# PSUM banks shared out again (three product buffers, one transpose bank, one sum bank) and the embedding-turn schedule split into finer steps

A Trainium2 kernel in raw Bass, reviewed for correctness before it was run.

## The reference

~~~python
import numpy as np
import jax
import jax.numpy as jnp
def _softmax(x, axis=-1):
    return jax.nn.softmax(x, axis=axis)
def _gelu(x):
    return jax.nn.gelu(x, approximate=True)
def _silu(x):
    return jax.nn.silu(x)
def _sigmoid(x):
    return jax.nn.sigmoid(x)
def _layernorm(x, axis=-1, eps=1e-05):
    m = jnp.mean(x, axis=axis, keepdims=True)
    v = jnp.var(x, axis=axis, keepdims=True)
    return (x - m) / jnp.sqrt(v + eps)
def _scatter_add(tgt, idx, src, axis=0):
    return tgt.at[idx].add(src)
def _segment_sum(src, seg, n):
    return jax.ops.segment_sum(src, seg, n)
kernel_name = 'mk_dlrm_tower_d1_rec_r8_5889e6'
def setup_inputs(seed: int=0):
    np.random.seed(seed)
    _w = jnp.asarray
    def _rec_inputs():
        import jax
        import jax.numpy as jnp
        _tk = jax.random.key(seed)
        dense_ctx = jax.random.normal(jax.random.fold_in(_tk, 190), (512, 16), jnp.float32)
        ids = jnp.stack([jax.random.randint(jax.random.fold_in(_tk, 200 + f), (512,), 0, v, jnp.int32) for f, v in enumerate([1250, 1250, 12500, 1250, 12500, 1250, 12500, 1250, 1000, 12500, 125000, 1250, 1250, 12500, 12500, 125000, 1250, 1000, 1250, 125000, 1250, 1000, 1250, 12500, 1250, 1250, 1250, 1250, 1250, 1250, 1250, 1250])], axis=1)
        tbl_0 = 0.05 * jax.random.normal(jax.random.fold_in(_tk, 500 + 0), (1250, 64), jnp.float32)
        tbl_1 = 0.05 * jax.random.normal(jax.random.fold_in(_tk, 500 + 1), (1250, 64), jnp.float32)
        tbl_2 = 0.05 * jax.random.normal(jax.random.fold_in(_tk, 500 + 2), (12500, 64), jnp.float32)
        tbl_3 = 0.05 * jax.random.normal(jax.random.fold_in(_tk, 500 + 3), (1250, 64), jnp.float32)
        tbl_4 = 0.05 * jax.random.normal(jax.random.fold_in(_tk, 500 + 4), (12500, 64), jnp.float32)
        tbl_5 = 0.05 * jax.random.normal(jax.random.fold_in(_tk, 500 + 5), (1250, 64), jnp.float32)
        tbl_6 = 0.05 * jax.random.normal(jax.random.fold_in(_tk, 500 + 6), (12500, 64), jnp.float32)
        tbl_7 = 0.05 * jax.random.normal(jax.random.fold_in(_tk, 500 + 7), (1250, 64), jnp.float32)
        tbl_8 = 0.05 * jax.random.normal(jax.random.fold_in(_tk, 500 + 8), (1000, 64), jnp.float32)
        tbl_9 = 0.05 * jax.random.normal(jax.random.fold_in(_tk, 500 + 9), (12500, 64), jnp.float32)
        tbl_10 = 0.05 * jax.random.normal(jax.random.fold_in(_tk, 500 + 10), (125000, 64), jnp.float32)
        tbl_11 = 0.05 * jax.random.normal(jax.random.fold_in(_tk, 500 + 11), (1250, 64), jnp.float32)
        tbl_12 = 0.05 * jax.random.normal(jax.random.fold_in(_tk, 500 + 12), (1250, 64), jnp.float32)
        tbl_13 = 0.05 * jax.random.normal(jax.random.fold_in(_tk, 500 + 13), (12500, 64), jnp.float32)
        tbl_14 = 0.05 * jax.random.normal(jax.random.fold_in(_tk, 500 + 14), (12500, 64), jnp.float32)
        tbl_15 = 0.05 * jax.random.normal(jax.random.fold_in(_tk, 500 + 15), (125000, 64), jnp.float32)
        tbl_16 = 0.05 * jax.random.normal(jax.random.fold_in(_tk, 500 + 16), (1250, 64), jnp.float32)
        tbl_17 = 0.05 * jax.random.normal(jax.random.fold_in(_tk, 500 + 17), (1000, 64), jnp.float32)
        tbl_18 = 0.05 * jax.random.normal(jax.random.fold_in(_tk, 500 + 18), (1250, 64), jnp.float32)
        tbl_19 = 0.05 * jax.random.normal(jax.random.fold_in(_tk, 500 + 19), (125000, 64), jnp.float32)
        tbl_20 = 0.05 * jax.random.normal(jax.random.fold_in(_tk, 500 + 20), (1250, 64), jnp.float32)
        tbl_21 = 0.05 * jax.random.normal(jax.random.fold_in(_tk, 500 + 21), (1000, 64), jnp.float32)
        tbl_22 = 0.05 * jax.random.normal(jax.random.fold_in(_tk, 500 + 22), (1250, 64), jnp.float32)
        tbl_23 = 0.05 * jax.random.normal(jax.random.fold_in(_tk, 500 + 23), (12500, 64), jnp.float32)
        tbl_24 = 0.05 * jax.random.normal(jax.random.fold_in(_tk, 500 + 24), (1250, 64), jnp.float32)
        tbl_25 = 0.05 * jax.random.normal(jax.random.fold_in(_tk, 500 + 25), (1250, 64), jnp.float32)
        tbl_26 = 0.05 * jax.random.normal(jax.random.fold_in(_tk, 500 + 26), (1250, 64), jnp.float32)
        tbl_27 = 0.05 * jax.random.normal(jax.random.fold_in(_tk, 500 + 27), (1250, 64), jnp.float32)
        tbl_28 = 0.05 * jax.random.normal(jax.random.fold_in(_tk, 500 + 28), (1250, 64), jnp.float32)
        tbl_29 = 0.05 * jax.random.normal(jax.random.fold_in(_tk, 500 + 29), (1250, 64), jnp.float32)
        tbl_30 = 0.05 * jax.random.normal(jax.random.fold_in(_tk, 500 + 30), (1250, 64), jnp.float32)
        tbl_31 = 0.05 * jax.random.normal(jax.random.fold_in(_tk, 500 + 31), (1250, 64), jnp.float32)
        _rk = jax.random.fold_in(_tk, 7)
        W_top1 = 0.0606339 * jax.random.normal(jax.random.fold_in(_tk, 801), (272, 512), jnp.float32)
        W_top2 = 0.0441942 * jax.random.normal(jax.random.fold_in(_tk, 802), (512, 256), jnp.float32)
        W_top3 = 0.0625 * jax.random.normal(jax.random.fold_in(_tk, 803), (256, 1), jnp.float32)
        b_top1 = jnp.zeros((512,), jnp.float32)
        b_top2 = jnp.zeros((256,), jnp.float32)
        return (dense_ctx, ids, tbl_0, tbl_1, tbl_2, tbl_3, tbl_4, tbl_5, tbl_6, tbl_7, tbl_8, tbl_9, tbl_10, tbl_11, tbl_12, tbl_13, tbl_14, tbl_15, tbl_16, tbl_17, tbl_18, tbl_19, tbl_20, tbl_21, tbl_22, tbl_23, tbl_24, tbl_25, tbl_26, tbl_27, tbl_28, tbl_29, tbl_30, tbl_31, W_top1, b_top1, W_top2, b_top2, W_top3)
    dense_ctx, ids, tbl_0, tbl_1, tbl_2, tbl_3, tbl_4, tbl_5, tbl_6, tbl_7, tbl_8, tbl_9, tbl_10, tbl_11, tbl_12, tbl_13, tbl_14, tbl_15, tbl_16, tbl_17, tbl_18, tbl_19, tbl_20, tbl_21, tbl_22, tbl_23, tbl_24, tbl_25, tbl_26, tbl_27, tbl_28, tbl_29, tbl_30, tbl_31, W_top1, b_top1, W_top2, b_top2, W_top3 = _rec_inputs()
    def _L0_rec_setup():
        import jax, jax.numpy as jnp
        import numpy as np
        EMB_DIM = 64
        NUM_FIELDS = 32
        NUM_PAIRS = NUM_FIELDS * (NUM_FIELDS - 1) // 2
        D1 = 256
        BATCH = 256
        key = jax.random.key(seed)
        k1, k2, k3 = jax.random.split(key, 3)
        feat_emb = jax.random.normal(k1, (BATCH, NUM_FIELDS, EMB_DIM), dtype=jnp.float32)
        lim_k = float(np.sqrt(6.0 / (EMB_DIM + EMB_DIM)))
        kernel = jax.random.uniform(k2, (EMB_DIM, NUM_PAIRS, EMB_DIM), minval=-lim_k, maxval=lim_k, dtype=jnp.float32)
        lim_w = float(np.sqrt(6.0 / (NUM_PAIRS + D1)))
        W = jax.random.uniform(k3, (D1, NUM_PAIRS), minval=-lim_w, maxval=lim_w, dtype=jnp.float32)
        b = jnp.zeros((D1,), dtype=jnp.float32)
        return {'feat_emb': feat_emb, 'kernel': kernel, 'W': W, 'b': b}
    _L0_rec_all = _L0_rec_setup()
    _L0_rec_in = {k: v for k, v in _L0_rec_all.items() if k in ('kernel', 'W', 'b')}
    del _L0_rec_all
    return {'dense_ctx': dense_ctx, 'ids': ids, 'tbl_0': tbl_0, 'tbl_1': tbl_1, 'tbl_2': tbl_2, 'tbl_3': tbl_3, 'tbl_4': tbl_4, 'tbl_5': tbl_5, 'tbl_6': tbl_6, 'tbl_7': tbl_7, 'tbl_8': tbl_8, 'tbl_9': tbl_9, 'tbl_10': tbl_10, 'tbl_11': tbl_11, 'tbl_12': tbl_12, 'tbl_13': tbl_13, 'tbl_14': tbl_14, 'tbl_15': tbl_15, 'tbl_16': tbl_16, 'tbl_17': tbl_17, 'tbl_18': tbl_18, 'tbl_19': tbl_19, 'tbl_20': tbl_20, 'tbl_21': tbl_21, 'tbl_22': tbl_22, 'tbl_23': tbl_23, 'tbl_24': tbl_24, 'tbl_25': tbl_25, 'tbl_26': tbl_26, 'tbl_27': tbl_27, 'tbl_28': tbl_28, 'tbl_29': tbl_29, 'tbl_30': tbl_30, 'tbl_31': tbl_31, 'W_top1': W_top1, 'b_top1': b_top1, 'W_top2': W_top2, 'b_top2': b_top2, 'W_top3': W_top3, 'L0_rec_kernel': _L0_rec_in['kernel'], 'L0_rec_W': _L0_rec_in['W'], 'L0_rec_b': _L0_rec_in['b']}
def reference(dense_ctx, ids, tbl_0, tbl_1, tbl_2, tbl_3, tbl_4, tbl_5, tbl_6, tbl_7, tbl_8, tbl_9, tbl_10, tbl_11, tbl_12, tbl_13, tbl_14, tbl_15, tbl_16, tbl_17, tbl_18, tbl_19, tbl_20, tbl_21, tbl_22, tbl_23, tbl_24, tbl_25, tbl_26, tbl_27, tbl_28, tbl_29, tbl_30, tbl_31, W_top1, b_top1, W_top2, b_top2, W_top3, L0_rec_kernel, L0_rec_W, L0_rec_b):
    import jax
    import jax.numpy as jnp
    def _L0_rec_ref(feat_emb, kernel, W, b):
        import jax, jax.numpy as jnp
        import numpy as np
        EMB_DIM = 64
        NUM_FIELDS = 32
        NUM_PAIRS = NUM_FIELDS * (NUM_FIELDS - 1) // 2
        D1 = 256
        BATCH = 256
        num_fields = feat_emb.shape[1]
        rows, cols = np.triu_indices(num_fields, k=1)
        p = feat_emb[:, rows, :]
        q = feat_emb[:, cols, :]
        pij = jnp.einsum('bpe,dpe,bpd->bp', p, kernel, q)
        return pij @ W.T + b
    e = jnp.stack([tbl_0[ids[:, 0]], tbl_1[ids[:, 1]], tbl_2[ids[:, 2]], tbl_3[ids[:, 3]], tbl_4[ids[:, 4]], tbl_5[ids[:, 5]], tbl_6[ids[:, 6]], tbl_7[ids[:, 7]], tbl_8[ids[:, 8]], tbl_9[ids[:, 9]], tbl_10[ids[:, 10]], tbl_11[ids[:, 11]], tbl_12[ids[:, 12]], tbl_13[ids[:, 13]], tbl_14[ids[:, 14]], tbl_15[ids[:, 15]], tbl_16[ids[:, 16]], tbl_17[ids[:, 17]], tbl_18[ids[:, 18]], tbl_19[ids[:, 19]], tbl_20[ids[:, 20]], tbl_21[ids[:, 21]], tbl_22[ids[:, 22]], tbl_23[ids[:, 23]], tbl_24[ids[:, 24]], tbl_25[ids[:, 25]], tbl_26[ids[:, 26]], tbl_27[ids[:, 27]], tbl_28[ids[:, 28]], tbl_29[ids[:, 29]], tbl_30[ids[:, 30]], tbl_31[ids[:, 31]]], axis=1)
    z = _L0_rec_ref(e, L0_rec_kernel, L0_rec_W, L0_rec_b)
    z = z.reshape(z.shape[0], -1)
    h = jnp.concatenate([z, dense_ctx], axis=1)
    h = jnp.maximum(h @ W_top1 + b_top1, 0.0)
    h = jnp.maximum(h @ W_top2 + b_top2, 0.0)
    y = h @ W_top3
    return y
_drawn_inputs = setup_inputs
def setup_inputs(seed=0):
    import zlib
    import numpy as np
    out = dict(_drawn_inputs(seed))
    spreads = {'b_top1': (0.0, 0.1), 'b_top2': (0.0, 0.1), 'L0_rec_b': (0.0, 0.1)}
    factors = {'tbl_0': 3.544,
     'tbl_1': 3.084,
     'tbl_2': 3.098,
     'tbl_3': 3.146,
     'tbl_4': 3.324,
     'tbl_5': 3.166,
     'tbl_6': 3.274,
     'tbl_7': 3.158,
     'tbl_8': 3.543,
     'tbl_9': 3.114,
     'tbl_10': 3.307,
     'tbl_11': 3.13,
     'tbl_12': 3.101,
     'tbl_13': 3.432,
     'tbl_14': 3.234,
     'tbl_15': 3.398,
     'tbl_16': 3.589,
     'tbl_17': 3.242,
     'tbl_18': 3.342,
     'tbl_19': 3.062,
     'tbl_20': 3.251,
     'tbl_21': 3.523,
     'tbl_22': 3.643,
     'tbl_23': 2.97,
     'tbl_24': 3.563,
     'tbl_25': 3.021,
     'tbl_26': 3.108,
     'tbl_27': 3.375,
     'tbl_28': 3.229,
     'tbl_29': 3.384,
     'tbl_30': 3.373,
     'tbl_31': 3.405}
    for name, (base, spread) in spreads.items():
        noise = np.random.default_rng([zlib.crc32(name.encode()), seed]).standard_normal(out[name].shape)
        drawn = base * np.exp(spread * noise) if base else spread * noise
        out[name] = jnp.asarray(drawn.astype(out[name].dtype))
    for name, factor in factors.items():
        out[name] = (out[name] * factor).astype(out[name].dtype)
    return out
~~~

## The kernel before

This version passed the check below.

~~~python
from contextlib import ExitStack
import concourse.bass as bass
from concourse import mybir
F32 = mybir.dt.float32
F32R = mybir.dt.float32r
U32 = mybir.dt.uint32
ALU = mybir.AluOpType
ACT = mybir.ActivationFunctionType
P = 128
BATCH = 512
FIELDS = 32
EMB = 64
D1 = 256
CTX = 16
H1, H2 = 512, 256
BT = BATCH // P
CHUNKS = FIELDS // 2
TILES = [(c, i) for c in range(CHUNKS) for i in range(2 * c + 1)]
NT = len(TILES)
GROUPS = NT // 2
COLS = 4
SLOTS = 16
WIN = COLS * SLOTS
WINS = NT // WIN
KS = 8
SLICES = NT // KS
K_RAW = 2
K_RING = 9
E_RING = 3
G_RING = 4
PROD_RING = 4
def LEAD(chunk):
    return 4 if chunk < 12 else 10
def pair_index(i, j):
    return i * FIELDS - i * (i + 1) // 2 + (j - i - 1)
def last_group(c):
    return ((c + 1) ** 2 - 1) // 2
def plan():
    steps, slices, chunks = [], 0, 0
    for g in range(GROUPS):
        room = (2 * g - KS) // KS + K_RING
        while chunks < CHUNKS and chunks <= TILES[min(NT - 1, 2 * g + 1 + LEAD(chunks))][0]:
            while slices < min(SLICES, room, 2 + 3 * chunks):
                steps.append(("split", slices))
                slices += 1
            steps.append(("fields", chunks))
            chunks += 1
        while slices < SLICES and KS * slices <= 2 * g + 1 + KS:
            steps.append(("split", slices))
            slices += 1
        steps.append(("group", g))
        if g % 4 == 3 and slices < min(SLICES, room):
            steps.append(("split", slices))
            slices += 1
    return steps
def build(nc, ids, tables, kern, w_pairs, b_int, dense_t, w1, b1, w2, b2, w3, ident, selector, out):
    steps = plan()
    with ExitStack() as ctx:
        def sb(name, shape, dt=F32):
            return ctx.enter_context(nc.sbuf_tensor(name, shape, dt))
        def sem(name):
            return ctx.enter_context(nc.semaphore(name))
        ids_sb = sb("ids_sb", [P, BT, FIELDS], U32)
        gathered = sb("gathered", [P, G_RING, BT, 2 * EMB])
        parts = sb("parts", [P, 2, BT, 2, 2 * EMB])
        x_split = sb("x_split", [P, FIELDS, BATCH], F32R)
        partner = sb("partner", [P, E_RING, BATCH])
        k_raw = sb("k_raw", [P, K_RAW, KS * P])
        k_hi = sb("k_hi", [P, K_RING, KS, P], F32R)
        k_lo = sb("k_lo", [P, K_RING, KS, P], F32R)
        prod = sb("prod", [P, PROD_RING, 2, BATCH])
        pair_sums = sb("pair_sums", [P, WINS, BATCH])
        ident_sb = sb("ident_sb", [P, P])
        sel_sb = sb("sel_sb", [P, 2 * 32 - 2])
        w_pairs_sb = sb("w_pairs_sb", [P, WINS, D1])
        w1c_sb = sb("w1c_sb", [CTX, H1])
        w1_sb = gathered[:, 0:2].rearrange("p r t n -> p (r t n)").rearrange("p (k n) -> p k n", n=H1)
        w2_sb = gathered[:, 2:4].rearrange("p r t n -> p (r t n)").rearrange("p (k n) -> p k n", n=H2)
        w3_sb = sb("w3_sb", [P, H2 // P])
        dense_sb = sb("dense_sb", [CTX, BATCH])
        b_int_sb = sb("b_int_sb", [P, D1 // P])
        b1_sb = sb("b1_sb", [P, H1 // P])
        b2_sb = sb("b2_sb", [P, H2 // P])
        y_sb = sb("y_sb", [1, BATCH])
        h1_sb = prod[:, 0:2].rearrange("p a b n -> p (a b) n")
        z_sb, h2_sb = prod[:, 2], prod[:, 3]
        t_ps = ctx.enter_context(nc.psum_tensor("t_ps", [P, 2, 2, BATCH], F32))
        tp_ps = ctx.enter_context(nc.psum_tensor("tp_ps", [P, 2, BATCH], F32))
        sum_ps = ctx.enter_context(nc.psum_tensor("sum_ps", [P, 2, BATCH], F32))
        ids_in = sem("ids_in")
        ident_in = sem("ident_in")
        top_in = sem("top_in")
        late_in = sem("late_in")
        raw_in = [sem(f"raw_in{r}") for r in range(K_RAW)]
        rows_in = [sem(f"rows_in{r}") for r in range(G_RING)]
        k_rounded = sem("k_rounded")
        k_ready = sem("k_ready")
        turned = sem("turned")
        high_ready = sem("high_ready")
        low_ready = sem("low_ready")
        turned_kept = sem("turned_kept")
        t_ready = sem("t_ready")
        prod_ready = sem("prod_ready")
        prod_used = sem("prod_used")
        window_kept = sem("window_kept")
        z_done = sem("z_done")
        z_kept = sem("z_kept")
        h1_done = sem("h1_done")
        h1_kept_a = sem("h1_kept_a")
        h1_kept_v = sem("h1_kept_v")
        h2_done = sem("h2_done")
        h2_kept_a = sem("h2_kept_a")
        h2_kept_v = sem("h2_kept_v")
        y_done = sem("y_done")
        y_kept = sem("y_kept")
        stored = sem("stored")
        block = ctx.enter_context(nc.Block())
        TOP = [(w_pairs_sb[:], w_pairs), (w1c_sb[:], w1[D1:D1 + CTX]),
               (w3_sb[:], w3), (dense_sb[:], dense_t), (b_int_sb[:], b_int), (b1_sb[:], b1), (b2_sb[:], b2)]
        n_top = 16 * len(TOP)
        @block.sync
        def _(sp):
            sp.dma_start(ids_sb[:], ids.bitcast(U32).rearrange("(t p) f -> p t f", p=P)).then_inc(ids_in, 16)
            sp.dma_start(ident_sb[:], ident).then_inc(ident_in, 16)
            sp.dma_start(sel_sb[:], selector).then_inc(ident_in, 16)
            for s in range(SLICES):
                if s >= K_RAW:
                    sp.wait_ge(k_ready, s - K_RAW + 1)
                for half in range(2):
                    sp.dma_start(k_raw[half * EMB:(half + 1) * EMB, s % K_RAW, :],
                                 kern[:, s * KS * P:(s + 1) * KS * P]).then_inc(raw_in[s % K_RAW], 16)
                if s == K_RAW:
                    for dst, src in TOP:
                        sp.dma_start(dst, src).then_inc(top_in, 16)
            sp.wait_ge(turned, 3 * CHUNKS)
            sp.dma_start(w1_sb, w1[0:D1].rearrange("(k p) n -> p k n", p=P)).then_inc(late_in, 16)
            sp.dma_start(w2_sb, w2.rearrange("(k p) n -> p k n", p=P)).then_inc(late_in, 16)
            sp.wait_ge(y_kept, 1)
            sp.dma_start(out.rearrange("b a -> a b"), y_sb[:]).then_inc(stored, 16)
            sp.wait_ge(stored, 16)
        @block.gpsimd
        def _(pool):
            pool.wait_ge(ids_in, 16)
            for c in range(CHUNKS):
                if c >= G_RING:
                    pool.wait_ge(turned, 3 * (c - G_RING) + 3)
                for f in range(2):
                    for t in range(BT):
                        pool.indirect_dma_start(
                            gathered[:, c % G_RING, t, f * EMB:(f + 1) * EMB], None, tables[2 * c + f],
                            bass.IndirectOffsetOnAxis(ap=ids_sb[:, t, 2 * c + f:2 * c + f + 1], axis=0),
                        ).then_inc(rows_in[c % G_RING], 16)
        @block.tensor
        def _(pe):
            def turn_fields(c):
                if c == 0:
                    pe.wait_ge(ident_in, 32)
                pe.wait_ge(low_ready, c + 1)
                for u in range(3):
                    n = 3 * c + u
                    if n >= 2:
                        pe.wait_ge(turned_kept, n - 1)
                    for t in range(BT):
                        rows = parts[:, c % 2, t, u] if u < 2 else gathered[:, c % G_RING, t]
                        mm = pe.transpose(tp_ps[:, n % 2, t * P:(t + 1) * P], rows, ident_sb[:])
                    mm.then_inc(turned, 1)
            def products(g):
                if g >= 2:
                    pe.wait_ge(prod_ready, g - 1)
                for h in range(2):
                    t = 2 * g + h
                    c, i = TILES[t]
                    s, k = t // KS, t % KS
                    if t % KS == 0:
                        pe.wait_ge(k_ready, s + 1)
                    if i == 0 or (i == 1 and h == 0):
                        pe.wait_ge(turned_kept, 3 * c + 2)
                    pe.matmul(t_ps[:, g % 2, h, :], k_hi[:, s % K_RING, k, :], x_split[:, i, :], start=True, stop=False)
                    mm = pe.matmul(t_ps[:, g % 2, h, :], k_lo[:, s % K_RING, k, :], x_split[:, i, :],
                                   start=False, stop=True)
                mm.then_inc(t_ready, 1)
            def reduce(q):
                w, k = q // SLOTS, q % SLOTS
                pe.wait_ge(prod_ready, 2 * q + 2)
                if k == 0 and w >= 2:
                    pe.wait_ge(window_kept, w - 1)
                for j in range(COLS):
                    t = COLS * q + j
                    mm = pe.matmul(sum_ps[32 * j:32 * j + 32, w % 2, :], sel_sb[:, 30 - 2 * k:62 - 2 * k],
                                   prod[:, (t // 2) % PROD_RING, t % 2, :], start=(k == 0), stop=(k == SLOTS - 1),
                                   tile_position=(0, 32 * j))
                mm.then_inc(prod_used, 1)
            for kind, n in steps:
                if kind == "fields":
                    turn_fields(n)
                if kind == "group":
                    products(n)
                    if n % 2 == 1 and n >= 3:
                        reduce((n - 3) // 2)
            reduce(GROUPS // 2 - 1)
            pe.wait_ge(top_in, n_top)
            pe.wait_ge(window_kept, WINS)
            for m in range(D1 // P):
                for w in range(WINS):
                    mm = pe.matmul(t_ps[:, 0, m, :], w_pairs_sb[:, w, m * P:(m + 1) * P], pair_sums[:, w, :],
                                   start=(w == 0), stop=(w == WINS - 1))
                mm.then_inc(z_done, 1)
            pe.wait_ge(late_in, 32)
            h1_ps = [t_ps[:, 1, 0, :], t_ps[:, 1, 1, :], tp_ps[:, 0, :], tp_ps[:, 1, :]]
            for n in range(H1 // P):
                pe.matmul(h1_ps[n], w1c_sb[:, n * P:(n + 1) * P], dense_sb[:], start=True, stop=False)
                for m in range(2):
                    if n == 0:
                        pe.wait_ge(z_kept, m + 1)
                    mm = pe.matmul(h1_ps[n], w1_sb[:, m, n * P:(n + 1) * P], z_sb[:, m, :], start=False, stop=(m == 1))
                mm.then_inc(h1_done, 1)
            for n in range(H2 // P):
                for m in range(H1 // P):
                    if n == 0:
                        pe.wait_ge(h1_kept_a if m % 2 == 0 else h1_kept_v, m // 2 + 1)
                    mm = pe.matmul(sum_ps[:, n, :], w2_sb[:, m, n * P:(n + 1) * P], h1_sb[:, m, :],
                                   start=(m == 0), stop=(m == H1 // P - 1))
                mm.then_inc(h2_done, 1)
            for m in range(H2 // P):
                pe.wait_ge(h2_kept_a if m == 0 else h2_kept_v, 1)
                mm = pe.matmul(t_ps[0:1, 0, 0, :], w3_sb[:, m:m + 1], h2_sb[:, m, :], start=(m == 0),
                               stop=(m == H2 // P - 1))
            mm.then_inc(y_done, 1)
        @block.scalar
        def _(act):
            def keep_window(w):
                act.wait_ge(prod_used, SLOTS * (w + 1))
                act.copy(pair_sums[:, w, :], sum_ps[:, w % 2, :]).then_inc(window_kept, 1)
            for kind, n in steps:
                if kind == "split":
                    act.wait_ge(raw_in[n % K_RAW], 32 * (n // K_RAW + 1))
                    if n >= K_RING:
                        act.wait_ge(t_ready, (n - K_RING + 1) * KS // 2)
                    act.copy(k_hi[:, n % K_RING].rearrange("p k m -> p (k m)"), k_raw[:, n % K_RAW, :]).then_inc(k_rounded, 1)
                if kind == "fields":
                    act.wait_ge(rows_in[n % G_RING], 2 * BT * 16 * (n // G_RING + 1))
                    if n >= 2:
                        act.wait_ge(turned, 3 * (n - 2) + 2)
                    rows = gathered[:, n % G_RING].rearrange("p t (f e) -> p t f e", f=2)
                    act.copy(parts[:, n % 2, :, :, 0:EMB].bitcast(F32R), rows).then_inc(high_ready, 1)
                    for u in range(3):
                        act.wait_ge(turned, 3 * n + u + 1)
                        if u == 2 and n >= E_RING:
                            act.wait_ge(prod_ready, last_group(n - E_RING) + 1)
                        dst = x_split[:, 2 * n + u, :] if u < 2 else partner[:, n % E_RING, :]
                        act.copy(dst, tp_ps[:, (3 * n + u) % 2, :]).then_inc(turned_kept, 1)
                if kind == "group" and n % 2 == 1 and n >= 3 and (n - 3) // 2 % SLOTS == 3 and (n - 3) // 2 >= SLOTS:
                    keep_window((n - 3) // 2 // SLOTS - 1)
            keep_window(WINS - 1)
            act.wait_ge(top_in, n_top)
            for m in range(2):
                act.wait_ge(z_done, m + 1)
                act.activation(z_sb[:, m, :], t_ps[:, 0, m, :], ACT.Identity, bias=b_int_sb[:, m:m + 1]).then_inc(z_kept, 1)
            act.wait_ge(h1_done, 1)
            act.activation(h1_sb[:, 0, :], t_ps[:, 1, 0, :], ACT.Relu, bias=b1_sb[:, 0:1]).then_inc(h1_kept_a, 1)
            act.wait_ge(h1_done, 3)
            act.activation(h1_sb[:, 2, :], tp_ps[:, 0, :], ACT.Relu, bias=b1_sb[:, 2:3]).then_inc(h1_kept_a, 1)
            act.wait_ge(h2_done, 1)
            act.activation(h2_sb[:, 0, :], sum_ps[:, 0, :], ACT.Relu, bias=b2_sb[:, 0:1]).then_inc(h2_kept_a, 1)
            act.wait_ge(y_done, 1)
            act.copy(y_sb[:], t_ps[0:1, 0, 0, :]).then_inc(y_kept, 1)
        @block.vector
        def _(dve):
            for kind, n in steps:
                if kind == "split":
                    dve.wait_ge(k_rounded, n + 1)
                    hi = k_hi[:, n % K_RING].rearrange("p k m -> p (k m)")
                    lo = k_lo[:, n % K_RING].rearrange("p k m -> p (k m)")
                    dve.tensor_tensor(lo, k_raw[:, n % K_RAW, :], hi.bitcast(F32), ALU.subtract).then_inc(k_ready, 1)
                if kind == "fields":
                    dve.wait_ge(high_ready, n + 1)
                    rows = gathered[:, n % G_RING].rearrange("p t (f e) -> p t f e", f=2)
                    dve.tensor_tensor(parts[:, n % 2, :, :, EMB:], rows, parts[:, n % 2, :, :, 0:EMB],
                                      ALU.subtract).then_inc(low_ready, 1)
                if kind == "group":
                    c0, c1 = TILES[2 * n][0], TILES[2 * n + 1][0]
                    dve.wait_ge(t_ready, n + 1)
                    if n >= PROD_RING:
                        dve.wait_ge(prod_used, (n - PROD_RING) // 2 + 1)
                    dve.wait_ge(turned_kept, 3 * c1 + 3)
                    a, b = c0 % E_RING, c1 % E_RING
                    q = partner[:, a:a + 1, :].broadcast_to([P, 2, BATCH])
                    if b == a + 1:
                        q = partner[:, a:b + 1, :]
                    if b < a:
                        q = partner[:, ::-(E_RING - 1), :]
                    dve.tensor_tensor(prod[:, n % PROD_RING], t_ps[:, n % 2], q, ALU.mult).then_inc(prod_ready, 1)
            dve.wait_ge(top_in, n_top)
            dve.wait_ge(h1_done, 2)
            dve.tensor_scalar(h1_sb[:, 1, :], t_ps[:, 1, 1, :], b1_sb[:, 1:2], 0.0, ALU.add, ALU.max).then_inc(h1_kept_v, 1)
            dve.wait_ge(h1_done, 4)
            dve.tensor_scalar(h1_sb[:, 3, :], tp_ps[:, 1, :], b1_sb[:, 3:4], 0.0, ALU.add, ALU.max).then_inc(h1_kept_v, 1)
            dve.wait_ge(h2_done, 2)
            dve.tensor_scalar(h2_sb[:, 1, :], sum_ps[:, 1, :], b2_sb[:, 1:2], 0.0, ALU.add, ALU.max).then_inc(h2_kept_v, 1)
def kernel(**inputs):
    import numpy as np
    import concourse.bacc as bacc
    from concourse.bass_utils import run_bass_kernel_spmd
    kern = np.asarray(inputs["L0_rec_kernel"])
    w = np.asarray(inputs["L0_rec_W"])
    kern_tiles = np.zeros((EMB, NT, 2, EMB), kern.dtype)
    w_pairs = np.zeros((P, WINS, D1), w.dtype)
    for t, (c, i) in enumerate(TILES):
        for h in range(2):
            j = 2 * c + h
            if i < j:
                kern_tiles[:, t, h, :] = kern[:, pair_index(i, j), :].T
                q, k = t // COLS, t // COLS % SLOTS
                w_pairs[32 * (t % COLS) + 2 * k + h, q // SLOTS, :] = w[:, pair_index(i, j)]
    selector = np.zeros((P, 62), np.float32)
    selector[0:EMB, 30] = 1
    selector[EMB:P, 31] = 1
    arrays = {
        "ids": np.asarray(inputs["ids"]),
        **{f"tbl_{f}": np.asarray(inputs[f"tbl_{f}"]) for f in range(FIELDS)},
        "kern": kern_tiles.reshape(EMB, NT * P),
        "w_pairs": w_pairs,
        "b_int": np.asarray(inputs["L0_rec_b"]).reshape(-1, P).T,
        "dense_t": np.asarray(inputs["dense_ctx"]).T,
        "w1": np.asarray(inputs["W_top1"]),
        "b1": np.asarray(inputs["b_top1"]).reshape(-1, P).T,
        "w2": np.asarray(inputs["W_top2"]),
        "b2": np.asarray(inputs["b_top2"]).reshape(-1, P).T,
        "w3": np.asarray(inputs["W_top3"]).reshape(-1, P).T,
        "ident": np.eye(P, dtype=np.float32),
        "selector": selector,
    }
    nc = bacc.Bacc("TRN2", target_bir_lowering=False, num_devices=1)
    arrays = {f"in_{name}": np.ascontiguousarray(a) for name, a in arrays.items()}
    aps = {name[3:]: nc.dram_tensor(name, a.shape, mybir.dt.from_np(a.dtype), kind="ExternalInput").ap()
           for name, a in arrays.items()}
    tables = [aps.pop(f"tbl_{f}") for f in range(FIELDS)]
    out = nc.dram_tensor("out_y", (BATCH, 1), F32, kind="ExternalOutput").ap()
    build(nc, tables=tables, out=out, **aps)
    return run_bass_kernel_spmd(nc, [arrays], core_ids=[0]).results[0]["out_y"]
~~~

## The change

The change gives the pair-product matmuls a third two-bank PSUM buffer, so that TensorE can run further ahead of VectorE's multiply. The two banks for this come from making the transpose buffer and the window-sum buffer single. The step that prepared a chunk's fields is cut into one `parts` step and three `turn` steps, spread over the groups before the chunk is needed, so a transpose's evacuation overlaps with products. The tail layers move to the new bank layout.

~~~diff
--- before.py
+++ after.py
@@ -25,33 +25,42 @@
 KS = 8
 SLICES = NT // KS
 K_RAW = 2
 K_RING = 9
+T_RING = 3
+LEAD = 8
 E_RING = 3
 G_RING = 4
 PROD_RING = 4
-def LEAD(chunk):
-    return 4 if chunk < 12 else 10
 def pair_index(i, j):
     return i * FIELDS - i * (i + 1) // 2 + (j - i - 1)
 def last_group(c):
     return ((c + 1) ** 2 - 1) // 2
 def plan():
-    steps, slices, chunks = [], 0, 0
+    steps, slices = [], 0
+    fields = [("parts", 0, 0)] + [("turn", 0, u) for u in range(3)]
+    for c in range(1, CHUNKS):
+        fields += [("parts", c, 0)] + [("turn", c, u) for u in range(3)]
+    done = 0
     for g in range(GROUPS):
         room = (2 * g - KS) // KS + K_RING
-        while chunks < CHUNKS and chunks <= TILES[min(NT - 1, 2 * g + 1 + LEAD(chunks))][0]:
-            while slices < min(SLICES, room, 2 + 3 * chunks):
-                steps.append(("split", slices))
-                slices += 1
-            steps.append(("fields", chunks))
-            chunks += 1
+        while done < len(fields):
+            kind, c, u = fields[done]
+            at = c * c - (LEAD if kind == "parts" else LEAD - 2 - 2 * u)
+            if c * c > 2 * g + 1 and at > 2 * g + 1:
+                break
+            if kind == "parts":
+                while slices < min(SLICES, room, 2 + 3 * c):
+                    steps.append(("split", slices, 0))
+                    slices += 1
+            steps.append(fields[done])
+            done += 1
         while slices < SLICES and KS * slices <= 2 * g + 1 + KS:
-            steps.append(("split", slices))
+            steps.append(("split", slices, 0))
             slices += 1
-        steps.append(("group", g))
+        steps.append(("group", g, 0))
         if g % 4 == 3 and slices < min(SLICES, room):
-            steps.append(("split", slices))
+            steps.append(("split", slices, 0))
             slices += 1
     return steps
 def build(nc, ids, tables, kern, w_pairs, b_int, dense_t, w1, b1, w2, b2, w3, ident, selector, out):
     steps = plan()
@@ -83,11 +92,11 @@
         b2_sb = sb("b2_sb", [P, H2 // P])
         y_sb = sb("y_sb", [1, BATCH])
         h1_sb = prod[:, 0:2].rearrange("p a b n -> p (a b) n")
         z_sb, h2_sb = prod[:, 2], prod[:, 3]
-        t_ps = ctx.enter_context(nc.psum_tensor("t_ps", [P, 2, 2, BATCH], F32))
-        tp_ps = ctx.enter_context(nc.psum_tensor("tp_ps", [P, 2, BATCH], F32))
-        sum_ps = ctx.enter_context(nc.psum_tensor("sum_ps", [P, 2, BATCH], F32))
+        t_ps = ctx.enter_context(nc.psum_tensor("t_ps", [P, T_RING, 2, BATCH], F32))
+        tp_ps = ctx.enter_context(nc.psum_tensor("tp_ps", [P, BATCH], F32))
+        sum_ps = ctx.enter_context(nc.psum_tensor("sum_ps", [P, BATCH], F32))
         ids_in = sem("ids_in")
         ident_in = sem("ident_in")
         top_in = sem("top_in")
         late_in = sem("late_in")
@@ -151,49 +160,48 @@
                             bass.IndirectOffsetOnAxis(ap=ids_sb[:, t, 2 * c + f:2 * c + f + 1], axis=0),
                         ).then_inc(rows_in[c % G_RING], 16)
         @block.tensor
         def _(pe):
-            def turn_fields(c):
-                if c == 0:
+            def turn(c, u):
+                if c == 0 and u == 0:
                     pe.wait_ge(ident_in, 32)
-                pe.wait_ge(low_ready, c + 1)
-                for u in range(3):
-                    n = 3 * c + u
-                    if n >= 2:
-                        pe.wait_ge(turned_kept, n - 1)
-                    for t in range(BT):
-                        rows = parts[:, c % 2, t, u] if u < 2 else gathered[:, c % G_RING, t]
-                        mm = pe.transpose(tp_ps[:, n % 2, t * P:(t + 1) * P], rows, ident_sb[:])
-                    mm.then_inc(turned, 1)
+                if u == 0:
+                    pe.wait_ge(low_ready, c + 1)
+                if 3 * c + u >= 1:
+                    pe.wait_ge(turned_kept, 3 * c + u)
+                for t in range(BT):
+                    rows = parts[:, c % 2, t, u] if u < 2 else gathered[:, c % G_RING, t]
+                    mm = pe.transpose(tp_ps[:, t * P:(t + 1) * P], rows, ident_sb[:])
+                mm.then_inc(turned, 1)
             def products(g):
-                if g >= 2:
-                    pe.wait_ge(prod_ready, g - 1)
+                if g >= T_RING:
+                    pe.wait_ge(prod_ready, g - T_RING + 1)
                 for h in range(2):
                     t = 2 * g + h
                     c, i = TILES[t]
                     s, k = t // KS, t % KS
                     if t % KS == 0:
                         pe.wait_ge(k_ready, s + 1)
                     if i == 0 or (i == 1 and h == 0):
                         pe.wait_ge(turned_kept, 3 * c + 2)
-                    pe.matmul(t_ps[:, g % 2, h, :], k_hi[:, s % K_RING, k, :], x_split[:, i, :], start=True, stop=False)
-                    mm = pe.matmul(t_ps[:, g % 2, h, :], k_lo[:, s % K_RING, k, :], x_split[:, i, :],
+                    pe.matmul(t_ps[:, g % T_RING, h, :], k_hi[:, s % K_RING, k, :], x_split[:, i, :], start=True, stop=False)
+                    mm = pe.matmul(t_ps[:, g % T_RING, h, :], k_lo[:, s % K_RING, k, :], x_split[:, i, :],
                                    start=False, stop=True)
                 mm.then_inc(t_ready, 1)
             def reduce(q):
                 w, k = q // SLOTS, q % SLOTS
                 pe.wait_ge(prod_ready, 2 * q + 2)
-                if k == 0 and w >= 2:
-                    pe.wait_ge(window_kept, w - 1)
+                if k == 0 and w >= 1:
+                    pe.wait_ge(window_kept, w)
                 for j in range(COLS):
                     t = COLS * q + j
-                    mm = pe.matmul(sum_ps[32 * j:32 * j + 32, w % 2, :], sel_sb[:, 30 - 2 * k:62 - 2 * k],
+                    mm = pe.matmul(sum_ps[32 * j:32 * j + 32, :], sel_sb[:, 30 - 2 * k:62 - 2 * k],
                                    prod[:, (t // 2) % PROD_RING, t % 2, :], start=(k == 0), stop=(k == SLOTS - 1),
                                    tile_position=(0, 32 * j))
                 mm.then_inc(prod_used, 1)
-            for kind, n in steps:
-                if kind == "fields":
-                    turn_fields(n)
+            for kind, n, u in steps:
+                if kind == "turn":
+                    turn(n, u)
                 if kind == "group":
                     products(n)
                     if n % 2 == 1 and n >= 3:
                         reduce((n - 3) // 2)
@@ -205,21 +213,22 @@
                     mm = pe.matmul(t_ps[:, 0, m, :], w_pairs_sb[:, w, m * P:(m + 1) * P], pair_sums[:, w, :],
                                    start=(w == 0), stop=(w == WINS - 1))
                 mm.then_inc(z_done, 1)
             pe.wait_ge(late_in, 32)
-            h1_ps = [t_ps[:, 1, 0, :], t_ps[:, 1, 1, :], tp_ps[:, 0, :], tp_ps[:, 1, :]]
+            h1_ps = [t_ps[:, 1, 0, :], t_ps[:, 1, 1, :], t_ps[:, 2, 0, :], t_ps[:, 2, 1, :]]
             for n in range(H1 // P):
                 pe.matmul(h1_ps[n], w1c_sb[:, n * P:(n + 1) * P], dense_sb[:], start=True, stop=False)
                 for m in range(2):
                     if n == 0:
                         pe.wait_ge(z_kept, m + 1)
                     mm = pe.matmul(h1_ps[n], w1_sb[:, m, n * P:(n + 1) * P], z_sb[:, m, :], start=False, stop=(m == 1))
                 mm.then_inc(h1_done, 1)
+            h2_ps = [tp_ps[:], sum_ps[:]]
             for n in range(H2 // P):
                 for m in range(H1 // P):
                     if n == 0:
                         pe.wait_ge(h1_kept_a if m % 2 == 0 else h1_kept_v, m // 2 + 1)
-                    mm = pe.matmul(sum_ps[:, n, :], w2_sb[:, m, n * P:(n + 1) * P], h1_sb[:, m, :],
+                    mm = pe.matmul(h2_ps[n], w2_sb[:, m, n * P:(n + 1) * P], h1_sb[:, m, :],
                                    start=(m == 0), stop=(m == H1 // P - 1))
                 mm.then_inc(h2_done, 1)
             for m in range(H2 // P):
                 pe.wait_ge(h2_kept_a if m == 0 else h2_kept_v, 1)
@@ -229,51 +238,51 @@
         @block.scalar
         def _(act):
             def keep_window(w):
                 act.wait_ge(prod_used, SLOTS * (w + 1))
-                act.copy(pair_sums[:, w, :], sum_ps[:, w % 2, :]).then_inc(window_kept, 1)
-            for kind, n in steps:
+                act.copy(pair_sums[:, w, :], sum_ps[:]).then_inc(window_kept, 1)
+            for kind, n, u in steps:
                 if kind == "split":
                     act.wait_ge(raw_in[n % K_RAW], 32 * (n // K_RAW + 1))
                     if n >= K_RING:
                         act.wait_ge(t_ready, (n - K_RING + 1) * KS // 2)
                     act.copy(k_hi[:, n % K_RING].rearrange("p k m -> p (k m)"), k_raw[:, n % K_RAW, :]).then_inc(k_rounded, 1)
-                if kind == "fields":
+                if kind == "parts":
                     act.wait_ge(rows_in[n % G_RING], 2 * BT * 16 * (n // G_RING + 1))
                     if n >= 2:
                         act.wait_ge(turned, 3 * (n - 2) + 2)
                     rows = gathered[:, n % G_RING].rearrange("p t (f e) -> p t f e", f=2)
                     act.copy(parts[:, n % 2, :, :, 0:EMB].bitcast(F32R), rows).then_inc(high_ready, 1)
-                    for u in range(3):
-                        act.wait_ge(turned, 3 * n + u + 1)
-                        if u == 2 and n >= E_RING:
-                            act.wait_ge(prod_ready, last_group(n - E_RING) + 1)
-                        dst = x_split[:, 2 * n + u, :] if u < 2 else partner[:, n % E_RING, :]
-                        act.copy(dst, tp_ps[:, (3 * n + u) % 2, :]).then_inc(turned_kept, 1)
-                if kind == "group" and n % 2 == 1 and n >= 3 and (n - 3) // 2 % SLOTS == 3 and (n - 3) // 2 >= SLOTS:
-                    keep_window((n - 3) // 2 // SLOTS - 1)
+                if kind == "turn":
+                    act.wait_ge(turned, 3 * n + u + 1)
+                    if u == 2 and n >= E_RING:
+                        act.wait_ge(prod_ready, last_group(n - E_RING) + 1)
+                    dst = x_split[:, 2 * n + u, :] if u < 2 else partner[:, n % E_RING, :]
+                    act.copy(dst, tp_ps[:]).then_inc(turned_kept, 1)
+                if kind == "group" and n % 2 == 1 and n >= 3 and (n - 3) // 2 % SLOTS == SLOTS - 1:
+                    keep_window((n - 3) // 2 // SLOTS)
             keep_window(WINS - 1)
             act.wait_ge(top_in, n_top)
             for m in range(2):
                 act.wait_ge(z_done, m + 1)
                 act.activation(z_sb[:, m, :], t_ps[:, 0, m, :], ACT.Identity, bias=b_int_sb[:, m:m + 1]).then_inc(z_kept, 1)
             act.wait_ge(h1_done, 1)
             act.activation(h1_sb[:, 0, :], t_ps[:, 1, 0, :], ACT.Relu, bias=b1_sb[:, 0:1]).then_inc(h1_kept_a, 1)
             act.wait_ge(h1_done, 3)
-            act.activation(h1_sb[:, 2, :], tp_ps[:, 0, :], ACT.Relu, bias=b1_sb[:, 2:3]).then_inc(h1_kept_a, 1)
+            act.activation(h1_sb[:, 2, :], t_ps[:, 2, 0, :], ACT.Relu, bias=b1_sb[:, 2:3]).then_inc(h1_kept_a, 1)
             act.wait_ge(h2_done, 1)
-            act.activation(h2_sb[:, 0, :], sum_ps[:, 0, :], ACT.Relu, bias=b2_sb[:, 0:1]).then_inc(h2_kept_a, 1)
+            act.activation(h2_sb[:, 0, :], tp_ps[:], ACT.Relu, bias=b2_sb[:, 0:1]).then_inc(h2_kept_a, 1)
             act.wait_ge(y_done, 1)
             act.copy(y_sb[:], t_ps[0:1, 0, 0, :]).then_inc(y_kept, 1)
         @block.vector
         def _(dve):
-            for kind, n in steps:
+            for kind, n, u in steps:
                 if kind == "split":
                     dve.wait_ge(k_rounded, n + 1)
                     hi = k_hi[:, n % K_RING].rearrange("p k m -> p (k m)")
                     lo = k_lo[:, n % K_RING].rearrange("p k m -> p (k m)")
                     dve.tensor_tensor(lo, k_raw[:, n % K_RAW, :], hi.bitcast(F32), ALU.subtract).then_inc(k_ready, 1)
-                if kind == "fields":
+                if kind == "parts":
                     dve.wait_ge(high_ready, n + 1)
                     rows = gathered[:, n % G_RING].rearrange("p t (f e) -> p t f e", f=2)
                     dve.tensor_tensor(parts[:, n % 2, :, :, EMB:], rows, parts[:, n % 2, :, :, 0:EMB],
                                       ALU.subtract).then_inc(low_ready, 1)
@@ -288,16 +297,16 @@
                     if b == a + 1:
                         q = partner[:, a:b + 1, :]
                     if b < a:
                         q = partner[:, ::-(E_RING - 1), :]
-                    dve.tensor_tensor(prod[:, n % PROD_RING], t_ps[:, n % 2], q, ALU.mult).then_inc(prod_ready, 1)
+                    dve.tensor_tensor(prod[:, n % PROD_RING], t_ps[:, n % T_RING], q, ALU.mult).then_inc(prod_ready, 1)
             dve.wait_ge(top_in, n_top)
             dve.wait_ge(h1_done, 2)
             dve.tensor_scalar(h1_sb[:, 1, :], t_ps[:, 1, 1, :], b1_sb[:, 1:2], 0.0, ALU.add, ALU.max).then_inc(h1_kept_v, 1)
             dve.wait_ge(h1_done, 4)
-            dve.tensor_scalar(h1_sb[:, 3, :], tp_ps[:, 1, :], b1_sb[:, 3:4], 0.0, ALU.add, ALU.max).then_inc(h1_kept_v, 1)
+            dve.tensor_scalar(h1_sb[:, 3, :], t_ps[:, 2, 1, :], b1_sb[:, 3:4], 0.0, ALU.add, ALU.max).then_inc(h1_kept_v, 1)
             dve.wait_ge(h2_done, 2)
-            dve.tensor_scalar(h2_sb[:, 1, :], sum_ps[:, 1, :], b2_sb[:, 1:2], 0.0, ALU.add, ALU.max).then_inc(h2_kept_v, 1)
+            dve.tensor_scalar(h2_sb[:, 1, :], sum_ps[:], b2_sb[:, 1:2], 0.0, ALU.add, ALU.max).then_inc(h2_kept_v, 1)
 def kernel(**inputs):
     import numpy as np
     import concourse.bacc as bacc
     from concourse.bass_utils import run_bass_kernel_spmd
~~~

## The check

The check is the build for the chip, then a run in the instruction-level simulator with its race detector on. The run must end, and the outputs must be finite and agree with the reference within bounds. The ways it can end:

A. it passes
B. a data race: two accesses to the same memory (SBUF, PSUM or DRAM) that nothing orders, a PSUM bank conflict among them
C. a semaphore race: a wait that different increments can meet, or an increment or clear that is not ordered with a wait and can change what the wait sees
D. deadlock or hang: instructions wait on each other for ever, whether the build finds the cycle, the simulator stops, or the run times out
E. NaN or inf turns up in an output or on the way
F. wrong values: finite, but they differ from the reference by more than the check allows
G. a read of memory that was never written or still holds another tile's data, or an access out of bounds
H. the build refuses the kernel: no space, an operand or instruction that the hardware rules do not allow, or a check of the builder such as low-precision accumulation
I. the chip stops the program with an error

## The review, before the run

**PSUM space.** `t_ps` is [128, 3, 2, 512] fp32, or 12 KiB and six banks. `tp_ps` and `sum_ps` take one bank each. The total is the eight 2 KiB banks that the Trainium skill's "PSUM — Partial Sum Buffer" page gives per partition, and every matmul output stays in one bank.

**Product ring.** `products(g)` writes `t_ps[:, g % T_RING]` after `pe.wait_ge(prod_ready, g - T_RING + 1)`. That is g-2 increments, so groups 0..g-3 have been read. VectorE indexes with the same modulus after `t_ready` n+1. Safe.

**Single transpose bank.** Turn n=3c+u waits `turned_kept` ≥ n, so all earlier copies have completed. ScalarE copies after `turned` ≥ n+1. This is strict alternation over 48 turns.

**Single sum bank.** This place deserves the least trust, because the evacuation point had to move with it.
- `keep_window` now fires where (n-3)//2 % 16 == 15. With n odd from 3 to 127, q runs 0..62, so it fires at q=15, 31, 47 (n=33, 65, 97) for windows 0, 1, 2. The call after the loop takes window 3.
- It waits `prod_used` ≥ 16(w+1), which is met by `reduce(q)` in TensorE's same group step.
- `reduce(16)`, at group 35, waits `window_kept` ≥ 1. Windows 2 and 3 wait for 2 and 3.
- Overwrite and read are ordered both ways, so there is no bank conflict. The `start` at k=0 clears each of the four quadrants separately.

**Step order and deadlock.** Fields stay in the order parts c, turn c 0..2, parts c+1. They appear once 2g+1 reaches c²-8, c²-6, c²-4 and c²-2. The first tile of chunk c is c², so all four precede its group.
- Turn (n,2) waits `prod_ready` ≥ last_group(n-3)+1. For n=3 it needs group 0 and is placed before group 3. For n=4 it needs group 1 and is placed before group 7. For n=15 it needs group 84 and is placed before group 111.
- A split under `room` needs (n-8)·4 ≤ g-4 groups, already issued. The forced loop has 8n ≤ 2g+9, which is looser still.
- VectorE's `prod_used` wait is met by a reduce in step n-1 or n-2. `reduce` at step n needs VectorE's group n-2. `t_ready` is incremented before `reduce` runs.
- Every wait points to an earlier step, or to an earlier action in the same step. No cycle.

**Other rings.**
- `parts[:, n % 2]` is rewritten after `turned` ≥ 3(n-2)+2, when both reading transposes are done.
- `gathered` is refilled after the third turn of chunk c-4. That turn is behind `low_ready`, so VectorE and ScalarE have read it too.
- `partner`, `prod`, `k_raw` and the K ring keep their earlier guards. `x_split` is written once per field.

**Tail.**
- `reduce(63)` waits `prod_ready` ≥ 128, so all six `t_ps` banks are free for z and h1. The four h1 outputs use four different banks, and the readers use the same indices.
- TensorE never waits for `turned_kept` ≥ 48 before h2 writes `tp_ps`. VectorE does, through `3 * c1 + 3` in the chunk-15 groups, and its `prod_ready` carries that order to TensorE.
- `sum_ps` is free through `window_kept` ≥ 4. h2 is read from `tp_ps` by ScalarE after one `h2_done` and from `sum_ps` by VectorE after two.
- y overwrites `t_ps[0:1, 0, 0, :]` after `z_kept`.
- z, h1 and h2 alias `prod` only after `reduce(63)` has read it.

**Counts, shapes, numerics.** Each engine unpacks three-element steps and ignores the kinds it does not run. Totals are 48 turns, 128 groups, 64 reductions, 4 windows and 32 splits. Each semaphore's producers are unchanged. Operand values and accumulation order are the same as in the passing version, and each accumulation group begins with `start=True`. No SBUF tensor grew, and no new read precedes its write.

Chances: A 93%, B 2%, C 1%, D 2%, E 0.3%, F 0.7%, G 0.4%, H 0.5%, I 0.1%.

Forecast: A.

## The result

The version passed the check.

## Which parts matter

Each of these was run through the same check:

- the change without its part at lines 240 to 264 (from `if kind == "fields":`) of the kernel before: was refused by the build ("IndexError: too many indices for AP: access pattern is 2-dimensional, but 3 were indexed /   line 348, in kernel: build(nc, tables=tables, out=out, **aps) /   line 238, in build: @block.scalar")
- the change without its part at lines 269 to 299 (from `for kind, n in steps:`) of the kernel before: was refused by the build ("ValueError: too many values to unpack (expected 2) /   line 348, in kernel: build(nc, tables=tables, out=out, **aps) /   line 276, in build: @block.vector")

## Why

The version passed the build and the simulator run with the race detector on, and the outputs agreed with the reference. What follows is the reading of the code that explains this. The orderings were not varied in any run.

**The single sum bank.** `sum_ps` now holds one window at a time, so window w must be copied out before the first reduction of window w+1.
- TensorE enforces this with `if k == 0 and w >= 1: pe.wait_ge(window_kept, w)`. `reduce(q)` for q up to 62 runs in the step of group 2q+3 (`reduce(63)` follows the loop), so `reduce(16)` is in the step of group 35.
- ScalarE's copy of window 0 had to move earlier in its own program. The new test `% SLOTS == SLOTS - 1` first holds at q=15, the step of group 33, before group 35.
- The copy waits for `prod_used` ≥ 16, which `reduce(15)` supplies in TensorE's step 33. The same pattern gives groups 65 and 97, and window 3 is copied after the loop.

The slip here would be to keep the old place, q=19, which is group 41.
- TensorE would stop at `reduce(16)`, waiting for `window_kept` ≥ 1.
- For chunk 9, c² is 81, so its three turns are planned just before groups 37, 38 and 39.
- ScalarE would reach turn (9, 0) after group 36 and before its copy at group 41. There it would wait for `turned` ≥ 28, which TensorE only gives after step 35.
- The two engines would wait on each other (not run).

**The single transpose bank.** `pe.wait_ge(turned_kept, 3 * c + u)` makes turn n wait for all n earlier copies, and ScalarE's copy waits for `turned` ≥ n+1. With the old threshold of n-1, the transposes could write `tp_ps` while ScalarE still read the previous turn (not run).

**The third product buffer.** Index and threshold moved together: `t_ps[:, g % T_RING, h, :]` goes with `pe.wait_ge(prod_ready, g - T_RING + 1)`. That is g-2 increments, which covers group g-3, the last reader of the buffer. The looser wait over a ring of two would have raced (not run).

**Finer steps.** All three engines walk the same list, and the order within the fields is kept. Turn (n, 2) overwrites the partner of chunk n-3, and the group it waits for comes earlier in the list: group 0 against group 3 for n=3, and group 84 against group 111 for n=15.

**Tail.** h2 now writes `tp_ps`. No TensorE line waits for the 48th copy directly. VectorE's `dve.wait_ge(turned_kept, 3 * c1 + 3)` does so in the last chunk, and `reduce(63)` then waits for VectorE's `prod_ready` ≥ 128. The h1 outputs use four `t_ps` banks, and both reading engines name the same ones.

**What the left-out parts show.** Both trials were refused by the build.
- Without the ScalarE part, an access with three indices met a two-dimensional tensor. By reading, the old tail's `tp_ps[:, 0, :]` and `sum_ps[:, 0, :]` have that form.
- Without the VectorE part, the two-name loop met the three-element steps.

These runs show that the shape change must reach ScalarE's code and the tuple change VectorE's. They do not test the waits or the place of `keep_window`. They also do not show whether the kernel became faster.

## On a chip

The pass gives no time on a chip, so whether three product buffers with single transpose and sum banks run faster is open; nothing shown measures it. A PSUM overlap that the simulator did not see could end on a chip with an error status or wrong data, according to the Trainium skill's page "PSUM — Partial Sum Buffer"; the code's waits are what rules it out.

## The review in hindsight

The forecast was right. The deciding step was the trace of `keep_window`: the review counted that it "fires at q=15, 31, 47 (n=33, 65, 97)" and set this against `reduce(16)` at group 35. That closed the deadlock over the single sum bank, and its check of the `prod_used` and `window_kept` waits closed the race.

The review also found the indirect order behind the reuse of `tp_ps` by h2, where TensorE itself has no wait on the last copy.

One gap is small but real. The review says "the evacuation point had to move with it" and does not work out why. The planned turns of chunk 9, before groups 37 to 39, show that the old place would have locked TensorE and ScalarE.

## What to carry to other kernels

When a ring of buffers shrinks to one, check the wait thresholds, and then check where the draining engine does its copy in its own program order. The copy must come before any step in which that engine waits for work the blocked engine has yet to do. When a tensor loses a dimension or a step tuple gains a field, the code of every engine that uses it must change together; here the build refused both versions that were run with part of one engine's change left out.
